# A change to a kernel

A Trainium2 kernel in Tile for eight cores. Each change is traced through the code before it is run; then its result is given, and at the end why.

## The inputs

From the reference program:

~~~python
kernel_name = 'mk_prb_d1_jaxref_r8_7a5701'
~~~

The reference program's inputs, by name, type and shape, before any split over the cores:

~~~text
L0_attn_x: bfloat16 [16, 512, 128]
L0_attn_Wqkv: bfloat16 [128, 384]
L0_attn_bqkv: bfloat16 [384]
L0_attn_Wout: bfloat16 [128, 128]
L0_attn_bout: bfloat16 [128]
L0_ffn_router_w1: bfloat16 [128, 128]
L0_ffn_router_w2: bfloat16 [128, 16]
L0_ffn_w1: bfloat16 [16, 128, 256]
L0_ffn_w2: bfloat16 [16, 128, 256]
L0_ffn_w3: bfloat16 [16, 256, 128]
~~~

## The kernel

This version passes the check below. Lines that stand in the diff are not repeated here, as marked.

~~~python
from contextlib import ExitStack
import ml_dtypes
import numpy as np
import concourse.bass as bass
from concourse import mybir
BF = mybir.dt.bfloat16
F32 = mybir.dt.float32
F16 = mybir.dt.float16
U32 = mybir.dt.uint32
ACT = mybir.ActivationFunctionType
ALU = mybir.AluOpType
AX = mybir.AxisListType
PSUM = bass.MemoryType.PSUM
def input_shard_spec():
    return {"L0_attn_x": (("core_a", "core_b", "hbm"), None, None)}
def _rope_table():
    theta = 10000.0 ** (-np.arange(0, 8, 2, dtype=np.float32) / 8)
# ... lines 18 to 24 stand in the diff
    wqkv, bqkv = ins["L0_attn_Wqkv"], ins["L0_attn_bqkv"]
    wout, bout = ins["L0_attn_Wout"], ins["L0_attn_bout"]
    rw1, rw2 = ins["L0_ffn_router_w1"], ins["L0_ffn_router_w2"]
    w1, w2, w3 = ins["L0_ffn_w1"], ins["L0_ffn_w2"], ins["L0_ffn_w3"]
    d_rope = nc.inline_tensor(_rope_table(), name="rope")
    d_id32 = nc.inline_tensor(np.eye(128, dtype=np.float32), name="id32")
    d_id16 = nc.inline_tensor(np.eye(128).astype(ml_dtypes.bfloat16), name="id16")
    d_iotap = nc.inline_tensor(
        (np.arange(128)[:, None] + 128 * np.arange(4)[None, :]).astype(np.float32), name="iotap")
    d_top = nc.dram_tensor("top_scratch", [2, 64, 32], F32)
    d_iota = nc.inline_tensor(
        np.broadcast_to(np.arange(512), (128, 512)).astype(np.float16).copy(), name="iota")
    with ExitStack() as es:
# ... lines 38 to 71 stand in the diff
        for q in range(2):
            s = slice(8 * q, 8 * q + 8)
            nc.sync.dma_start(out=w1_sb[:, s, :], in_=w1[s, :, :].rearrange("e d f -> d e f"))
# ... lines 75 to 88 stand in the diff
        def pads(b):
            nc.gpsimd.memset(qaug[b][:, :, :, 24:32], 0.0)
# ... lines 91 to 137 stand in the diff
        xh = [const.tile([128, 512], BF, name=f"xh{b}") for b in range(2)]
# ... lines 139 to 163 stand in the diff
        def st_b(b, t):
            pq = pq_of[b, t]
            tr = work.tile([128, 2, 16, 8], F32, name="trope", tag="trope")
# ... lines 167 to 192 stand in the diff
                    aug[:, t, 4 * hg:4 * hg + 4, :].rearrange("p n s -> p (n s)"), id16[:])
            d = dst[:, :, 128 * t:128 * t + 128]
            if b == 0 and which == 0:
                nc.vector.tensor_copy(d, pt[:])
# ... lines 197 to 253 stand in the diff
            rl = work.tile([128, 2, 4, 1], F32, name="rl", tag="rl")
            nc.vector.reciprocal(rl[:], po[:, :, :, 8:9])
            nc.vector.tensor_tensor(
                attn[b][:, 2 * qh:2 * qh + 2, 32 * hg:32 * hg + 32].rearrange(
                    "p i (g d) -> p i g d", d=8),
                po[:, :, :, 0:8], rl[:].to_broadcast([128, 2, 4, 8]), ALU.mult)
        NEG = -3.0e38
        logits = const.tile([64, 512], F32, name="logits")
        top = const.tile([64, 2, 32], F32, name="top")
        sinfo = const.tile([128, 2, 8], F32, name="sinfo")
        irow = const.tile([128, 2, 512], F32, name="irow")
        sel = const.tile([128, 8, 512], BF, name="sel")
        selT = const.tile([128, 8, 512], BF, name="selT")
        xgT = const.tile([128, 2, 16, 32], BF, name="xgT")
# ... lines 268 to 286 stand in the diff
            nc.scalar.copy(logits[:], pl[:])
        idx = const.tile([64, 32], U32, name="idx")
        tv = const.tile([64, 32], F32, name="tv")
        nm = const.tile([64, 1], F32, name="nm")
        z = const.tile([64, 2], F32, name="z")
        ev = const.tile([64, 32], F32, name="ev")
        cur = {0: logits}
        def topk(r, part):
            s = slice(8 * r, 8 * r + 8)
            if part == 0:
                nc.vector.max(tv[:, s], cur[r][:])
                if r == 0:
                    nc.vector.tensor_scalar(nm[:], tv[:, 0:1], -1.0, None, ALU.mult)
                    junk = work.tile([64, 512], BF, name="junk", tag="junk")
                    nc.scalar.activation(junk[:], logits[:], ACT.Exp, bias=nm[:],
                                         accum_out=z[:, 0:1])
            elif part == 1:
                nc.vector.max_index(idx[:, s], tv[:, s], cur[r][:])
            else:
                cur[r + 1] = work.tile([64, 512], F32, name="lg", tag="lg")
# ... lines 307 to 345 stand in the diff
                        nc.tensor.matmul(
                            pg[:, wi, e, c, :].rearrange("p (b s) -> p b s", b=2),
# ... lines 348 to 391 stand in the diff
                st_a(0, t)
            if 1 <= t < 5:
                st_b(0, t - 1)
                st_c(0, t - 1)
# ... lines 396 to 405 stand in the diff
        LAG = 3
# ... lines 407 to 467 stand in the diff
~~~

## The check

Each version is built for the chip and then run in the instruction-level simulator with its race detector on. The run must end, and the outputs must be finite and agree with the reference within bounds. A version can fail by a data race, a semaphore race, a deadlock, NaN or inf, wrong values, a read of memory that it has not written, or a refusal by the build. The simulator fills memory that was never written with NaN and refuses most reads of bytes that still belong to an earlier tile. Tile gives a tile its slot at its first write; tiles of one tag take their slots in the order in which the code first writes them, while other ready work may be reordered; a deadlock over slots is found when the kernel is built.

## Change 1, to the kernel above

~~~diff
--- before.py
+++ after.py
@@ -18,7 +18,7 @@
     freqs = np.arange(512, dtype=np.float32)[:, None] * theta[None, :]
     emb = np.concatenate([np.sin(freqs), np.cos(freqs)], axis=-1)
     both = np.stack([emb / np.sqrt(8.0), emb], axis=1).astype(np.float32)
-    return np.ascontiguousarray(both.reshape(4, 128, 2, 8).transpose(1, 0, 2, 3))
+    return np.ascontiguousarray(both.reshape(128, 4, 2, 8))
 def kernel(tc, ins, outs):
     nc = tc.nc
     x, out = ins["L0_attn_x"], outs[0]
@@ -38,34 +38,37 @@
         const = es.enter_context(tc.tile_pool(name="const", bufs=1))
         work = es.enter_context(tc.tile_pool(name="work", bufs=2))
         ps_s = es.enter_context(tc.tile_pool(name="ps_s", bufs=2, space=PSUM))
-        ps_t = es.enter_context(tc.tile_pool(name="ps_t", bufs=2, space=PSUM))
-        ps_m = es.enter_context(tc.tile_pool(name="ps_m", bufs=2, space=PSUM))
+        ps_t = es.enter_context(tc.tile_pool(name="ps_t", bufs=3, space=PSUM))
+        ps_v = es.enter_context(tc.tile_pool(name="ps_v", bufs=1, space=PSUM))
+        man = es.enter_context(tc.manual_schedule(engines={
+            mybir.EngineType.PE, mybir.EngineType.Activation, mybir.EngineType.DVE,
+            mybir.EngineType.Pool}))
         x_sb = const.tile([128, 8, 128], BF, name="x_sb")
-        xr = x[:, :, :].rearrange("b (t p) d -> p b t d", p=128)
-        for b in range(2):
-            nc.sync.dma_start(out=x_sb[:, 4 * b:4 * b + 4, :], in_=xr[:, b])
-        wq_sb = const.tile([128, 384], BF, name="wq_sb")
-        nc.scalar.dma_start(out=wq_sb[:], in_=wqkv[:, :])
-        bq_sb = const.tile([1, 384], BF, name="bq_sb")
-        nc.scalar.dma_start(out=bq_sb[:], in_=bqkv[:].unsqueeze(0))
+        xr = x[:, :, :].rearrange("b (p t) d -> p b t d", t=4)
+        w_hi = const.tile([128, 384], BF, name="w_hi")
+        bias = const.tile([128, 384], BF, name="bias")
         rope = const.tile([128, 4, 2, 8], F32, name="rope_sb")
+        id32 = const.tile([128, 128], F32, name="id32_sb")
+        id16 = const.tile([128, 128], BF, name="id16_sb")
+        nc.sync.dma_start(out=x_sb[:, 0:4, :], in_=xr[:, 0])
+        nc.scalar.dma_start(out=w_hi[:], in_=wqkv[:, :])
+        nc.scalar.dma_start(out=bias[0:1, :], in_=bqkv[:].unsqueeze(0))
+        nc.sync.dma_start(out=id32[:], in_=d_id32[:, :])
         nc.scalar.dma_start(out=rope[:], in_=d_rope[:, :, :, :])
-        id32 = const.tile([128, 128], F32, name="id32_sb")
-        nc.sync.dma_start(out=id32[:], in_=d_id32[:, :])
-        id16 = const.tile([128, 128], BF, name="id16_sb")
         nc.sync.dma_start(out=id16[:], in_=d_id16[:, :])
-        iota = const.tile([128, 512], F16, name="iota_sb")
-        nc.sync.dma_start(out=iota[:], in_=d_iota[:, :])
+        nc.sync.dma_start(out=x_sb[:, 4:8, :], in_=xr[:, 1])
+        rw1_b = const.tile([128, 128], BF, name="rw1_b")
+        nc.sync.dma_start(out=rw1_b[:], in_=rw1[:, :])
+        rw2_b = const.tile([128, 16], BF, name="rw2_b")
+        nc.sync.dma_start(out=rw2_b[:], in_=rw2[:, :])
         iotap = const.tile([128, 4], F32, name="iotap_sb")
         nc.sync.dma_start(out=iotap[:], in_=d_iotap[:, :])
         wo_sb = const.tile([128, 128], BF, name="wo_sb")
         nc.sync.dma_start(out=wo_sb[:], in_=wout[:, :])
         bo_sb = const.tile([128, 128], BF, name="bo_sb")
         nc.sync.dma_start(out=bo_sb[:], in_=bout[:].partition_broadcast(128))
-        rw1_b = const.tile([128, 128], BF, name="rw1_b")
-        nc.sync.dma_start(out=rw1_b[:], in_=rw1[:, :])
-        rw2_b = const.tile([128, 16], BF, name="rw2_b")
-        nc.sync.dma_start(out=rw2_b[:], in_=rw2[:, :])
+        iota = const.tile([128, 512], F16, name="iota_sb")
+        nc.sync.dma_start(out=iota[:], in_=d_iota[:, :])
         w1_sb = const.tile([128, 16, 256], BF, name="w1_sb")
         w2_sb = const.tile([128, 16, 256], BF, name="w2_sb")
         w3_sb = const.tile([128, 16, 2, 128], BF, name="w3_sb")
@@ -75,14 +78,13 @@
             nc.sync.dma_start(out=w2_sb[:, s, :], in_=w2[s, :, :].rearrange("e d f -> d e f"))
             nc.sync.dma_start(out=w3_sb[:, s, :, :],
                               in_=w3[s, :, :].rearrange("e (c f) d -> f e c d", f=128))
-        eps = const.tile([128, 1], F32, name="eps")
-        nc.vector.memset(eps[:], 1e-5)
+        warm = const.tile([128, 512], BF, name="warm")
+        nc.vector.memset(warm[:], 0.0)
         ones = const.tile([128, 128], BF, name="ones")
         nc.vector.memset(ones[:], 1.0)
-        warm = const.tile([128, 512], BF, name="warm")
-        nc.vector.memset(warm[:], 0.0)
-        bias = const.tile([128, 384], BF, name="bias")
-        nc.gpsimd.memset(bias[:], 0.0)
+        nc.vector.memset(bias[32:33, :], 0.0)
+        dumA = const.tile([128, 1], F32, name="dumA")
+        nc.scalar.activation(dumA[:], ones[:, 0:1], ACT.Exp)
         qaug = [const.tile([128, 4, 16, 32], BF, name=f"qaug{b}") for b in range(2)]
         kaug = [const.tile([128, 4, 16, 32], BF, name=f"kaug{b}") for b in range(2)]
         vaug = [const.tile([128, 4, 16, 32], BF, name=f"vaug{b}") for b in range(2)]
@@ -91,47 +93,37 @@
             nc.gpsimd.memset(kaug[b][:, :, :, 24:32], 1.0)
             nc.gpsimd.memset(vaug[b][:, :, :, 8:32], 1.0)
         pads(0)
-        man = es.enter_context(tc.manual_schedule(engines={
-            mybir.EngineType.PE, mybir.EngineType.Activation, mybir.EngineType.DVE}))
-        for _ in range(18):
-            pw = ps_m.tile([128, 512], F32, name="p_w", tag="m")
-            nc.tensor.matmul(pw[:, 0:384], lhsT=ones[:], rhs=warm[:, 0:384], start=True, stop=True)
-        w_hi = const.tile([128, 384], BF, name="w_hi")
-        w_lo = const.tile([128, 256], BF, name="w_lo")
-        w_eff = const.tile([128, 256], F32, name="w_eff")
-        b_eff = const.tile([1, 256], F32, name="b_eff")
-        b_lo = const.tile([1, 256], BF, name="b_lo")
-        def rotfold(src, dst):
+        for _ in range(14):
+            pw = ps_t.tile([128, 512], F32, name="p_w", tag="t")
+            nc.tensor.matmul(pw[:, 0:384], lhsT=warm[:, 0:128], rhs=warm[:, 0:384],
+                             start=True, stop=True)
+        w_rot = const.tile([128, 256], BF, name="w_rot")
+        def rotate(src, dst):
             s3 = src[:, 0:256].rearrange("p (h d) -> p h d", d=8)
-            d3 = dst[:].rearrange("p (h d) -> p h d", d=8)
-            nc.gpsimd.tensor_sub(d3[:, :, 0:4], s3[:, :, 0:4], s3[:, :, 1::2])
-            nc.gpsimd.tensor_add(d3[:, :, 4:8], s3[:, :, 4:8], s3[:, :, 0::2])
-        rotfold(wq_sb, w_eff)
-        rotfold(bq_sb, b_eff)
-        nc.gpsimd.tensor_copy(w_hi[:, 0:256], w_eff[:])
-        nc.gpsimd.tensor_copy(w_hi[:, 256:384], wq_sb[:, 256:384])
-        nc.gpsimd.tensor_sub(w_lo[:], w_eff[:], w_hi[:, 0:256])
-        nc.gpsimd.tensor_copy(bias[0:1, 0:256], b_eff[:])
-        nc.gpsimd.tensor_copy(bias[0:1, 256:384], bq_sb[:, 256:384])
-        nc.gpsimd.tensor_sub(b_lo[:], b_eff[:], bias[0:1, 0:256])
-        nc.gpsimd.tensor_copy(bias[32:33, 0:256], b_lo[:])
+            d3 = dst[:, 0:256].rearrange("p (h d) -> p h d", d=8)
+            nc.gpsimd.tensor_scalar(d3[:, :, 0:4], s3[:, :, 1::2], -1.0, None, ALU.mult)
+            nc.gpsimd.tensor_copy(d3[:, :, 4:8], s3[:, :, 0::2])
+        rotate(w_hi, w_rot)
+        rotate(bias[0:1, :], bias[32:33, :])
+        bias2 = bias
         stats = const.tile([128, 8, 6], F32, name="stats")
         mv = const.tile([128, 8, 2], F32, name="mv")
-        std = const.tile([128, 8], F32, name="std")
         rstd = const.tile([128, 8], F32, name="rstd")
+        ve = const.tile([128, 8], F32, name="ve")
+        mhalf = const.tile([128, 4], F32, name="mhalf")
+        nc.vector.memset(mhalf[:], -0.5)
         xn = const.tile([128, 8, 128], F32, name="xn")
         xnb = const.tile([128, 8, 128], BF, name="xnb")
         xres = const.tile([128, 8, 128], F32, name="xres")
         def ln_stats(b):
+            s = slice(4 * b, 4 * b + 4)
             for t in range(4 * b, 4 * b + 4):
                 nc.vector.bn_stats(stats[:, t, :], x_sb[:, t, :])
             for t in range(4 * b, 4 * b + 4):
                 nc.vector.bn_aggr(mv[:, t, :], stats[:, t, :])
-            s = slice(4 * b, 4 * b + 4)
-            nc.scalar.activation(std[:, s], mv[:, s, 1], ACT.Sqrt, bias=eps[:])
+            nc.gpsimd.tensor_scalar(ve[:, s], mv[:, s, 1], 1e-5, None, ALU.add)
+            nc.gpsimd.tensor_tensor(rstd[:, s], ve[:, s], mhalf[:], ALU.pow)
         def ln_apply(b, eng):
-            s = slice(4 * b, 4 * b + 4)
-            nc.vector.reciprocal(rstd[:, s], std[:, s])
             for t in range(4 * b, 4 * b + 4):
                 eng.tensor_scalar(xn[:, t, :], x_sb[:, t, :], mv[:, t, 0:1],
                                   rstd[:, t:t + 1], ALU.subtract, ALU.mult)
@@ -139,25 +131,39 @@
         xl = [const.tile([128, 512], BF, name=f"xl{b}") for b in range(2)]
         qT = [const.tile([128, 4, 512], BF, name=f"qT{b}") for b in range(2)]
         kT = [const.tile([128, 4, 512], BF, name=f"kT{b}") for b in range(2)]
-        pool_ps = {0: (ps_t, "t"), 1: (ps_m, "m")}
+        def tps(name, shape=(128, 512), dt=F32):
+            return ps_t.tile(list(shape), dt, name=name, tag="t")
+        def sps(name):
+            return ps_s.tile([128, 2, 512], F32, name=name, tag="s")
         def xpose_x(b):
-            p = ps_m.tile([128, 512], F32, name="p_xnT", tag="m")
-            for t in range(4):
-                nc.tensor.transpose(p[:, 128 * t:128 * t + 128], xn[:, 4 * b + t, :], id32[:])
-            for u in range(2):
-                s = slice(256 * u, 256 * u + 256)
-                nc.scalar.copy(xh[b][:, s], p[:, s])
-                nc.vector.tensor_tensor(xl[b][:, s], p[:, s], xh[b][:, s], ALU.subtract)
+            if b == 0:
+                pp = sps("p_xnT")
+                for u in range(2):
+                    p = pp[:, u, 0:256]
+                    for t in range(2):
+                        nc.tensor.transpose(p[:, 128 * t:128 * t + 128], xn[:, 2 * u + t, :], id32[:])
+                    s = slice(256 * u, 256 * u + 256)
+                    nc.scalar.copy(xh[b][:, s], p)
+                    nc.vector.tensor_tensor(xl[b][:, s], p, xh[b][:, s], ALU.subtract)
+            else:
+                p = tps("p_xnT")
+                for t in range(4):
+                    nc.tensor.transpose(p[:, 128 * t:128 * t + 128], xn[:, 4 + t, :], id32[:])
+                xf = work.tile([128, 512], F32, name="xf", tag="xf")
+                nc.scalar.copy(xh[b][:], p[:])
+                nc.scalar.copy(xf[:], p[:])
+                nc.gpsimd.tensor_sub(xl[b][:], xf[:], xh[b][:])
         pq_of, tr_of = {}, {}
         def st_a(b, t):
-            if b == 0:
-                pq = ps_s.tile([128, 2, 512], F32, name="p_qkv", tag="s")[:, 0, 0:384]
-            else:
-                pq = ps_m.tile([128, 512], F32, name="p_qkv", tag="m")[:, 0:384]
+            pq = sps("p_qkv")[:, 0, 0:384]
             ts = slice(128 * t, 128 * t + 128)
-            nc.tensor.matmul(pq, lhsT=ones[:], rhs=bias[:], start=True, stop=False)
+            nc.tensor.matmul(pq, lhsT=ones[0:1, :], rhs=bias[0:1, :], start=True, stop=False)
             nc.tensor.matmul(pq, lhsT=xh[b][:, ts], rhs=w_hi[:], start=False, stop=False)
-            nc.tensor.matmul(pq[:, 0:256], lhsT=xh[b][:, ts], rhs=w_lo[:], start=False, stop=False,
+            nc.tensor.matmul(pq[:, 0:256], lhsT=ones[32:33, :], rhs=bias[32:33, 0:256], start=False,
+                             stop=False, skip_group_check=True)
+            nc.tensor.matmul(pq[:, 0:256], lhsT=xh[b][:, ts], rhs=w_rot[:], start=False, stop=False,
+                             skip_group_check=True)
+            nc.tensor.matmul(pq[:, 0:256], lhsT=xl[b][:, ts], rhs=w_rot[:], start=False, stop=False,
                              skip_group_check=True)
             nc.tensor.matmul(pq, lhsT=xl[b][:, ts], rhs=w_hi[:], start=False, stop=True)
             pq_of[b, t] = pq
@@ -167,26 +173,30 @@
             nc.vector.tensor_tensor(
                 tr[:], pq[:, 0:256].rearrange("p (q h d) -> p q h d", q=2, d=8),
                 rope[:, t, :, :].unsqueeze(2).to_broadcast([128, 2, 16, 8]), ALU.mult)
-            nc.scalar.copy(vaug[b][:, t, :, 0:8],
-                           pq[:, 256:384].rearrange("p (h d) -> p h d", d=8))
+            vs = pq[:, 256:384].rearrange("p (h d) -> p h d", d=8)
+            if b == 0:
+                nc.scalar.copy(vaug[b][:, t, :, 0:8], vs)
+            else:
+                nc.vector.tensor_copy(vaug[b][:, t, :, 0:8], vs)
             tr_of[b, t] = tr
         def st_c(b, t):
             tr = tr_of[b, t]
             qa, ka = qaug[b][:, t], kaug[b][:, t]
-            nc.scalar.copy(qa[:, :, 0:16].rearrange("p n (r d) -> p n r d", d=8),
-                           tr[:, 0].unsqueeze(2).to_broadcast([128, 16, 2, 8]))
+            qd = qa[:, :, 0:16].rearrange("p n (r d) -> p n r d", d=8)
+            qs = tr[:, 0].unsqueeze(2).to_broadcast([128, 16, 2, 8])
             kd = ka[:, :, 0:32].rearrange("p n (r d) -> p n r d", d=16)[:, :, :, 0:8]
             ks = tr[:, 1].unsqueeze(2).to_broadcast([128, 16, 2, 8])
             if b == 0:
                 nc.vector.tensor_copy(kd, ks)
+                nc.scalar.copy(qd, qs)
             else:
-                nc.scalar.copy(kd, ks)
+                nc.gpsimd.tensor_copy(kd, ks)
+                nc.gpsimd.tensor_copy(qd, qs)
             nc.gpsimd.tensor_sub(ka[:, :, 8:16], tr[:, 1], ka[:, :, 0:8])
             nc.gpsimd.tensor_sub(qa[:, :, 16:24], tr[:, 0], qa[:, :, 0:8])
         def st_d(b, t, which):
-            pool, tag = pool_ps[b]
             aug, dst = ((kaug[b], kT[b]), (qaug[b], qT[b]))[which]
-            pt = pool.tile([128, 4, 128], BF, name="p_tr", tag=tag)
+            pt = tps("p_tr", (128, 4, 128), BF)
             for hg in range(4):
                 nc.tensor.transpose(
                     pt[:, hg, :],
@@ -197,57 +207,53 @@
             else:
                 nc.scalar.copy(d, pt[:])
         blocks = [(b, qh, hg) for b in range(2) for qh in range(2) for hg in range(4)]
-        ngm_of, pT_of, pv_of, oT_of = {}, {}, {}, {}
+        pT_of, pv_of, oT_of, qm_of = {}, {}, {}, {}
         def smax(k, i, gp):
             b, qh, hg = blocks[k]
-            if (i, gp) == (0, 0):
-                ngm_of[k] = work.tile([128, 2, 4], BF, name="ngm", tag="ngm")
             qs = 256 * qh + 128 * i
-            ps = ps_s.tile([128, 2, 512], F32, name="p_s", tag="s")
+            ps = sps("p_s")
             for j in range(2):
                 r = slice(64 * gp + 32 * j, 64 * gp + 32 * j + 24)
                 nc.tensor.matmul(ps[:, j, :], lhsT=qT[b][r, hg, qs:qs + 128],
                                  rhs=kT[b][r, hg, :], start=True, stop=True)
-            nc.vector.tensor_reduce(ngm_of[k][:, i, 2 * gp:2 * gp + 2], ps[:], AX.X, ALU.max,
+            h0 = 4 * hg + 2 * gp
+            nc.vector.tensor_reduce(qaug[b][:, 2 * qh + i, h0:h0 + 2, 24], ps[:], AX.X, ALU.max,
                                     negate=True)
-        def mrows(k):
+        def qmax(k):
             b, qh, hg = blocks[k]
-            pm = ps_m.tile([4, 256], BF, name="p_m", tag="m")
+            pm = tps("p_m", (128, 256), BF)
             for i in range(2):
-                nc.tensor.transpose(pm[:, 128 * i:128 * i + 128], ngm_of[k][:, i, :], id16[:])
-            mrow = work.tile([4, 256], BF, name="mrow", tag="mrow")
-            nc.scalar.copy(mrow[:], pm[:])
-            for g in range(4):
-                nc.sync.dma_start(
-                    out=qT[b][32 * g + 24:32 * g + 25, hg, 256 * qh:256 * qh + 256],
-                    in_=mrow[g:g + 1, :])
+                nc.tensor.transpose(
+                    pm[:, 128 * i:128 * i + 128],
+                    qaug[b][:, 2 * qh + i, 4 * hg:4 * hg + 4, :].rearrange("p n s -> p (n s)"), id16[:])
+            qm_of[k] = work.tile([128, 256], BF, name="qm", tag="qm")
+            nc.scalar.copy(qm_of[k][:], pm[:])
         attn = [const.tile([128, 4, 128], BF, name=f"attn{b}") for b in range(2)]
         def expo(k, kk, g):
             b, qh, hg = blocks[k]
             if (kk, g) == (0, 0):
                 pT_of[k] = work.tile([128, 4, 4, 256], BF, name="pT", tag="pT")
             r = slice(32 * g, 32 * g + 25)
-            st = ps_t.tile([128, 2, 256], F32, name="p_st", tag="t")
+            st = tps("p_st", (128, 2, 256))
             for j in range(2):
                 kt = 2 * kk + j
                 nc.tensor.matmul(st[:, j, :], lhsT=kT[b][r, hg, 128 * kt:128 * kt + 128],
-                                 rhs=qT[b][r, hg, 256 * qh:256 * qh + 256], start=True, stop=True)
+                                 rhs=qm_of[k][r, :], start=True, stop=True)
             nc.scalar.activation(pT_of[k][:, g, 2 * kk:2 * kk + 2, :], st[:], ACT.Exp)
-        def pvmm(k):
+        def pvmm(k, kt):
             b, qh, hg = blocks[k]
-            pv = ps_m.tile([128, 256], F32, name="p_pv", tag="m")
-            pv_of[k] = pv
-            for kt in range(4):
-                for g in range(4):
-                    nc.tensor.matmul(pv[32 * g:32 * g + 32, :],
-                                     lhsT=vaug[b][:, kt, 4 * hg + g, :],
-                                     rhs=pT_of[k][:, g, kt, :], start=kt == 0, stop=kt == 3)
-        def oevac(k):
-            oT_of[k] = work.tile([128, 256], F32, name="oT", tag="oT")
-            nc.scalar.copy(oT_of[k][:], pv_of[k][:])
+            if kt == 0:
+                pv_of[k] = ps_v.tile([128, 256], F32, name="p_pv", tag="v")
+            for g in range(4):
+                nc.tensor.matmul(pv_of[k][32 * g:32 * g + 32, :],
+                                 lhsT=vaug[b][:, kt, 4 * hg + g, :],
+                                 rhs=pT_of[k][:, g, kt, :], start=kt == 0, stop=kt == 3)
+            if kt == 3:
+                oT_of[k] = work.tile([128, 256], F32, name="oT", tag="oT")
+                nc.scalar.copy(oT_of[k][:], pv_of[k][:])
         def onorm(k):
             b, qh, hg = blocks[k]
-            po = ps_m.tile([128, 2, 4, 32], F32, name="p_o", tag="m")
+            po = sps("p_o")[:, 0, 0:256].rearrange("p (i g s) -> p i g s", i=2, g=4)
             for i in range(2):
                 nc.tensor.transpose(po[:, i].rearrange("p g s -> p (g s)"),
                                     oT_of[k][:, 128 * i:128 * i + 128], id32[:])
@@ -268,19 +274,20 @@
         eo = const.tile([128, 8, 128], BF, name="eo")
         hT = const.tile([128, 16, 2, 2, 32], BF, name="hT")
         rw2_f = const.tile([128, 32], F32, name="rw2_f")
-        nc.gpsimd.memset(rw2_f[:], 0.0)
-        nc.gpsimd.tensor_scalar(rw2_f[:, 0:16], rw2_b[:], 0.5, 0.0, ALU.mult, ALU.add)
         hid = {}
         def router1(b):
-            ph = ps_m.tile([128, 512], F32, name="p_h", tag="m")
+            ph = tps("p_h")
             nc.tensor.matmul(ph[:], lhsT=rw1_b[:], rhs=xh[b][:], start=True, stop=False)
             nc.tensor.matmul(ph[:], lhsT=rw1_b[:], rhs=xl[b][:], start=False, stop=True)
             th = work.tile([128, 512], F32, name="th", tag="th")
             nc.scalar.activation(th[:], ph[:], ACT.Tanh, scale=0.5)
+            hf = work.tile([128, 512], F32, name="xf", tag="xf")
+            nc.scalar.copy(hf[:], ph[:])
             hid[b] = work.tile([128, 512], F32, name="hid", tag="hid")
-            nc.vector.scalar_tensor_tensor(hid[b][:], th[:], 1.0, ph[:], ALU.add, ALU.mult)
+            nc.gpsimd.tensor_mul(th[:], th[:], hf[:])
+            nc.gpsimd.tensor_add(hid[b][:], th[:], hf[:])
         def router2():
-            pl = ps_m.tile([64, 512], F32, name="p_l", tag="m")
+            pl = tps("p_l", (64, 512))
             for b in range(2):
                 nc.tensor.matmul(pl[32 * b:32 * b + 32, :], lhsT=rw2_f[:], rhs=hid[b][:],
                                  start=True, stop=True)
@@ -307,39 +314,39 @@
                 nc.vector.match_replace(cur[r + 1][:], tv[:, s], cur[r][:], NEG)
         def topw():
             nc.scalar.activation(ev[:], tv[:], ACT.Exp, bias=nm[:], accum_out=z[:, 1:2])
+            nc.gpsimd.tensor_copy(top[:, 0, :], idx[:])
+        def topw2():
             den = work.tile([64, 2], F32, name="den", tag="den")
             nc.vector.scalar_tensor_tensor(den[:, 0:1], z[:, 0:1], 1e-9, z[:, 1:2],
                                            ALU.mult, ALU.add)
             nc.vector.reciprocal(den[:, 1:2], den[:, 0:1])
-            nc.gpsimd.tensor_copy(top[:, 0, :], idx[:])
             nc.vector.tensor_scalar(top[:, 1, :], ev[:], den[:, 1:2], 0.5, ALU.mult, ALU.mult)
             nc.sync.dma_start(out=d_top[:, :, :].rearrange("c p s -> p c s"), in_=top[:])
             for b in range(2):
                 nc.sync.dma_start(
                     out=irow[:, b, :],
                     in_=d_top[0, 32 * b:32 * b + 16, :].flatten().partition_broadcast(128))
+            for b in range(2):
                 for c in range(2):
                     nc.sync.dma_start(
                         out=sinfo[:, c, 4 * b:4 * b + 4],
                         in_=d_top[c, 32 * b:32 * b + 16, :].flatten().rearrange("(j p) -> p j", p=128),
                         allow_slow_non_contiguous=True)
-        def onehots():
-            for b in range(2):
-                for t in range(4):
-                    nc.gpsimd.tensor_scalar(selT[:, 4 * b + t, :], irow[:, b, :],
-                                            iotap[:, t:t + 1], None, ALU.is_equal)
-            for j in range(8):
-                nc.gpsimd.tensor_scalar(sel[:, j, :], iota[:], sinfo[:, 0, j:j + 1], None,
-                                        ALU.is_equal)
+        def mk_selT(b):
+            for t in range(4):
+                nc.gpsimd.tensor_scalar(selT[:, 4 * b + t, :], irow[:, b, :],
+                                        iotap[:, t:t + 1], None, ALU.is_equal)
+        def mk_sel(j):
+            nc.gpsimd.tensor_scalar(sel[:, j, :], iota[:], sinfo[:, 0, j:j + 1], None,
+                                    ALU.is_equal)
         def dispatch(b):
-            px = ps_m.tile([128, 512], F32, name="p_xg", tag="m")
+            px = tps("p_xg")
             for t in range(4):
                 nc.tensor.matmul(px[:], lhsT=xnb[:, 4 * b + t, :], rhs=selT[:, 4 * b + t, :],
                                  start=t == 0, stop=t == 3)
             nc.scalar.copy(xgT[:, b].rearrange("p e s -> p (e s)"), px[:])
-        pg_of, th_of = {}, {}
         def ffn_in(e2):
-            pg = ps_m.tile([128, 2, 2, 2, 64], F32, name="p_g", tag="m")
+            pg = tps("p_g", (128, 2, 2, 2, 64))
             for e in range(2):
                 for c in range(2):
                     for wi, w in enumerate((w1_sb, w2_sb)):
@@ -348,44 +355,63 @@
                             lhsT=w[:, 2 * e2 + e, 128 * c:128 * c + 128],
                             rhs=xgT[:, :, 2 * e2 + e, :], start=True, stop=True)
             th = work.tile([128, 256], F32, name="fth", tag="fth")
-            gate = pg[:, 0].rearrange("p e c n -> p (e c n)")
-            val = pg[:, 1].rearrange("p e c n -> p (e c n)")
-            nc.scalar.activation(th[:], gate, ACT.Tanh, scale=0.5)
-            u = work.tile([128, 256], F32, name="fu", tag="fu")
-            nc.vector.scalar_tensor_tensor(u[:], th[:], 1.0, gate, ALU.add, ALU.mult)
-            nc.vector.tensor_tensor(
-                hT[:, 2 * e2:2 * e2 + 2].rearrange("p e c b s -> p (e c b s)"), u[:], val, ALU.mult)
-        def ffn_out(j):
-            b, e4 = j // 4, j % 4
-            pe = ps_m.tile([128, 128], F32, name="p_eo", tag="m")
-            for c in range(2):
-                for el in range(4):
-                    e = 4 * e4 + el
-                    nc.tensor.matmul(pe[32 * el:32 * el + 32, :], lhsT=hT[:, e, c, b, :],
-                                     rhs=w3_sb[:, e, c, :], start=c == 0, stop=c == 1)
-            nc.scalar.activation(eo[:, j, :], pe[:], ACT.Copy, scale=sinfo[:, 1, j:j + 1])
-        y = const.tile([128, 8, 128], BF, name="y")
-        aT_of = {}
-        def final_a(b, qh):
-            pa = ps_m.tile([128, 256], BF, name="p_at", tag="m")
+            nc.scalar.activation(th[:], pg[:, 0].rearrange("p e c n -> p (e c n)"), ACT.Tanh, scale=0.5)
+            gv = work.tile([128, 2, 256], F32, name="fgv", tag="fgv")
+            nc.scalar.copy(gv[:], pg[:].rearrange("p w e c n -> p w (e c n)"))
+            m = work.tile([128, 2, 256], F32, name="fm", tag="fm")
+            nc.gpsimd.tensor_mul(m[:, 0], gv[:, 0], gv[:, 1])
+            nc.gpsimd.tensor_mul(m[:, 1], m[:, 0], th[:])
+            nc.gpsimd.tensor_add(hT[:, 2 * e2:2 * e2 + 2].rearrange("p e c b s -> p (e c b s)"),
+                                 m[:, 0], m[:, 1])
+        def ffn_out(j0):
+            pe = tps("p_eo", (128, 2, 128))
+            for jj in range(2):
+                b, e4 = (j0 + jj) // 4, (j0 + jj) % 4
+                for c in range(2):
+                    for el in range(4):
+                        e = 4 * e4 + el
+                        nc.tensor.matmul(pe[32 * el:32 * el + 32, jj, :], lhsT=hT[:, e, c, b, :],
+                                         rhs=w3_sb[:, e, c, :], start=c == 0, stop=c == 1)
+            for jj in range(2):
+                j = j0 + jj
+                nc.scalar.activation(eo[:, j, :], pe[:, jj], ACT.Copy, scale=sinfo[:, 1, j:j + 1])
+        units = [(b, qh) for b in range(2) for qh in range(2)]
+        y = {u: const.tile([128, 256], BF, name=f"y{u[0]}{u[1]}") for u in units}
+        every = {u: const.tile([128, 8, 256], BF, name=f"every{u[0]}{u[1]}") for u in units}
+        aT_of, cc_of = {}, {}
+        def open_cc():
+            cc_of[0] = es.enter_context(tc.collective(
+                replica_groups=[list(range(8))], shared_outs=[every[u][:] for u in units], sems=4))
+        def final_a(u):
+            b, qh = u
+            pa = tps("p_at", (128, 256), BF)
             for i in range(2):
                 nc.tensor.transpose(pa[:, 128 * i:128 * i + 128], attn[b][:, 2 * qh + i, :], id16[:])
-            aT_of[b, qh] = work.tile([128, 256], BF, name="aT", tag="aT")
-            nc.scalar.copy(aT_of[b, qh][:], pa[:])
-        def final_b(b, qh):
-            pf = ps_m.tile([128, 2, 128], F32, name="p_f", tag="m")
+            aT_of[u] = work.tile([128, 256], BF, name="aT", tag="aT")
+            nc.scalar.copy(aT_of[u][:], pa[:])
+        def final_b(u):
+            b, qh = u
+            pf = sps("p_f")[:, 0, 0:256].rearrange("p (i d) -> p i d", i=2)
             for i in range(2):
                 q0 = 256 * qh + 128 * i
                 for j in range(4):
                     nc.tensor.matmul(pf[:, i, :], lhsT=sel[:, 4 * b + j, q0:q0 + 128],
                                      rhs=eo[:, 4 * b + j, :], start=j == 0, stop=False)
-                nc.tensor.matmul(pf[:, i, :], lhsT=aT_of[b, qh][:, 128 * i:128 * i + 128],
+                nc.tensor.matmul(pf[:, i, :], lhsT=aT_of[u][:, 128 * i:128 * i + 128],
                                  rhs=wo_sb[:], start=False, stop=True)
             t0 = 4 * b + 2 * qh
-            nc.vector.tensor_tensor(y[:, t0:t0 + 2, :], pf[:], xres[:, t0:t0 + 2, :], ALU.add)
+            nc.vector.tensor_tensor(y[u][:].rearrange("p (i d) -> p i d", i=2), pf,
+                                    xres[:, t0:t0 + 2, :], ALU.add)
+            cc, n = cc_of[0], 2 * b + qh
+            inc = cc.remote_dma_broadcast_einops(every[u][:], y[u][:], remote_sem=cc.sems[n],
+                                                 repeat="R p f -> S p R f")
+            cc.wait_inc(cc.sems[n], inc, acquire=[every[u][:]])
+            nc.sync.dma_start(
+                out=out[:, :, :].rearrange("(r b) (p t) d -> b p r (t d)", b=2, t=4)[
+                    b, :, :, 256 * qh:256 * qh + 256],
+                in_=every[u][:])
         ln_stats(0)
         ln_apply(0, nc.vector)
-        ln_stats(1)
         xpose_x(0)
         for t in range(7):
             if t < 4:
@@ -396,10 +422,11 @@
             if 2 <= t < 6:
                 st_d(0, t - 2, 0)
                 st_d(0, t - 2, 1)
-        for t in range(8):
-            nc.gpsimd.tensor_copy(xnb[:, t, :], xn[:, t, :]) if t < 4 else None
+        def rw2_prep():
+            nc.gpsimd.memset(rw2_f[:], 0.0)
+            nc.gpsimd.tensor_scalar(rw2_f[:, 0:16], rw2_b[:], 0.5, 0.0, ALU.mult, ALU.add)
         def late_pool():
-            for t in range(4, 8):
+            for t in range(8):
                 nc.gpsimd.tensor_copy(xnb[:, t, :], xn[:, t, :])
             for t in range(8):
                 nc.gpsimd.tensor_add(xres[:, t, :], x_sb[:, t, :], bo_sb[:])
@@ -407,61 +434,60 @@
         extra = {}
         def at(step, fn, *args):
             extra.setdefault(step, []).append(lambda: fn(*args))
-        at(0, pads, 1)
+        at(0, ln_stats, 1)
         at(0, ln_apply, 1, nc.gpsimd)
-        at(2, xpose_x, 1)
+        at(0, rw2_prep)
+        at(1, router1, 0)
+        at(3, xpose_x, 1)
+        at(3, pads, 1)
+        at(5, router1, 1)
+        at(8, router2)
         for t in range(4):
-            at(4 + 2 * t, st_a, 1, t)
-            at(5 + 2 * t, st_b, 1, t)
-            at(5 + 2 * t, st_c, 1, t)
-            at(7 + 2 * t, st_d, 1, t, 0)
-            at(8 + 2 * t, st_d, 1, t, 1)
-        at(3, router1, 0)
-        at(6, router1, 1)
-        at(9, late_pool)
-        at(9, router2)
+            at(6 + 3 * t, st_a, 1, t)
+            at(6 + 3 * t, st_b, 1, t)
+            at(6 + 3 * t, st_c, 1, t)
+            at(9 + 3 * t, st_d, 1, t, 0)
+            at(10 + 3 * t, st_d, 1, t, 1)
+        at(14, open_cc)
+        at(18, late_pool)
         s = 10
         for r in range(4):
             for part in range(3 if r < 3 else 2):
-                at(s // 1, topk, r, part)
+                at(s, topk, r, part)
                 s += 1
-        at(21, topw)
-        at(23, onehots)
-        at(36, dispatch, 0)
-        at(37, dispatch, 1)
+        at(s, topw)
+        at(s + 2, topw2)
+        at(25, mk_selT, 0)
+        at(25, mk_selT, 1)
+        at(35, dispatch, 0)
+        at(36, dispatch, 1)
         for e2 in range(8):
-            at(39 + e2, ffn_in, e2)
+            at(38 + int(1.5 * e2), ffn_in, e2)
         for j in range(8):
-            at(48 + j, ffn_out, j)
-        at(55, final_a, 0, 0)
-        at(56, final_a, 0, 1)
-        at(57, final_b, 0, 0)
-        at(58, final_b, 0, 1)
-        at(60, final_a, 1, 0)
-        at(62, final_b, 1, 0)
+            at(46 + j, mk_sel, j)
+        for j in range(4):
+            at(50 + j, ffn_out, 2 * j)
+        at(54, final_a, (0, 0))
+        at(55, final_b, (0, 0))
+        at(56, final_a, (0, 1))
+        at(57, final_b, (0, 1))
+        BASE = 4 + LAG
+        at(4 * 11 + BASE + 8, final_a, (1, 0))
+        at(4 * 11 + BASE + 9, final_b, (1, 0))
         for k in range(16):
-            at(4 * k + 4, mrows, k)
-            at(4 * k + 4 + LAG + 5, pvmm, k)
-            at(4 * k + 4 + LAG + 5, oevac, k)
-            at(4 * k + 4 + LAG + 7, onorm, k)
-        at(4 * 15 + 4 + LAG + 8, final_a, 1, 1)
-        at(4 * 15 + 4 + LAG + 9, final_b, 1, 1)
-        for d in range(64 + LAG + 14):
+            at(4 * k + 5, qmax, k)
+            for kt in range(4):
+                at(4 * k + BASE + 2 + kt, pvmm, k, kt)
+            at(4 * k + BASE + 6, onorm, k)
+        at(4 * 15 + BASE + 7, final_a, (1, 1))
+        at(4 * 15 + BASE + 8, final_b, (1, 1))
+        for d in range(64 + BASE + 8):
             if d < 64:
                 smax(d // 4, (d % 4) // 2, d % 2)
-            e = d - 4 - LAG
+            e = d - BASE
             if 0 <= e < 64:
                 for c in range(2):
                     n = 2 * (e % 4) + c
                     expo(e // 4, n // 4, n % 4)
             for fn in extra.get(d, ()):
                 fn()
-        every = const.tile([128, 8, 1024], BF, name="every")
-        yf = y[:].rearrange("p t d -> p (t d)")
-        with tc.collective(replica_groups=[list(range(8))], shared_outs=[every[:]], sems=1) as cc:
-            (recv,) = cc.sems
-            inc = cc.remote_dma_broadcast_einops(every[:], yf, remote_sem=recv, repeat="R p f -> S p R f")
-            cc.wait_inc(recv, inc, acquire=[every[:]])
-        nc.sync.dma_start(
-            out=out[:, :, :].rearrange("(r b) (t p) d -> p r (b t) d", r=8, p=128),
-            in_=every[:].rearrange("p r (n d) -> p r n d", d=128))
~~~

### Trace

1. The hunks, in order.
 - Rope table: token index becomes 4p+t.
 - Pools and loads: `ps_m` removed, `ps_t` 3 buffers, `ps_v` 1; manual order now includes Pool and opens earlier; `x` loaded as `(p t)`; weights go directly into `w_hi` and `bias[0:1]`.
 - Constants: `bias` row 32, `dumA`, warm-up on tag "t".
 - Folding: `w_rot` and bias row 32 replace `w_eff`/`w_lo`; rstd by `ALU.pow` on Pool.
 - `xpose_x`, `st_a` to `st_d`: new PSUM tags, six matmuls per group, more Pool copies.
 - `smax`/`qmax`: the negated maximum goes into `qaug` column 24, with no row DMAs.
 - `expo`, `pvmm`, `onorm`; router, top-k, FFN; four-unit broadcast `every[u]`, `cc.sems[n]`; new step table.

2. PSUM space. `sps` is [128,2,512] F32, 4 KiB, two banks, with 2 buffers: 4 banks. `ps_t` takes 3 and `ps_v` 1. The total is 8 of 8. `p_g` is 2·2·2·64·4 = 2048 bytes, one bank. Space closes.

3. Token permutation. `xr` puts token 4p+t at [p, t]. The rope reshape `both.reshape(128, 4, 2, 8)` gives the same pair. `xh` column 128t+p is then a position, and logits and indices are in positions. `iotap` holds p+128t, which selects `xnb[:, 4b+t]` at partition p; `iota` compared with `sinfo` gives columns `q0 = 256*qh + 128*i`, tile t = 2qh+i. The output view `(p t) d -> b p r (t d)` sliced at 256qh covers t = 2qh and 2qh+1, matching `y[u]` as (i d). The mapping is consistent.

4. Folded weights. The old result was s[0:4]−s[1::2] and s[4:8]+s[0::2]. `rotate` writes −s[1::2] into 0:4 and s[0::2] into 4:8, both exact in bf16. `st_a` sums xh·w_hi, xh·w_rot, xl·w_rot, xl·w_hi and both bias rows, so the value is the same. The `start=True` bias matmul covers all 384 columns and 128 partitions, so later matmuls add.

5. Does `bias` expose unwritten rows? Only rows 0 and 32 are written, and only `bias[0:1]` and `bias[32:33, 0:256]` are read. Row 32 is memset on Vector, then `rotate` fills 0:256 on Pool; Tile tracks the overlap. Pool moving partition 0 to 32 is a form the old code had (`tensor_copy(bias[32:33...], b_lo[:])`). Closed.

6. Do the K=1 matmuls at rows 0 and 32 collide in one bank? The Trainium skill's PSUM page warns that two TensorE writes from different row tiles of one tiling mode into one bank × quadrant raise a collision. The issue order here is row 0, then `xh` with K=128, then row 32, then K=128 again. A full-height matmul using every row group stands between the two row tiles, and PE is in manual order. They are therefore never neighbours. The pair in `smax` writes `ps[:, 0]` and `ps[:, 1]`, separate banks; the pair in `expo` shares one row group. This is a residual risk, not a found fault.

7. LayerNorm on Pool. `ve`, `mhalf` and `rstd` are SBUF, and `mhalf` is memset before `ln_stats(0)`. The result is (var+1e-5)^−0.5, equal to the old reciprocal of a square root. The printed lines do not establish whether the builder accepts pow there; the Trainium skill does not say.

8. Does Pool touch PSUM? `xpose_x(1)` copies to `xf` first, `router1` to `hf`, `ffn_in` to `gv`; `kd`/`qd` read `tr`, which is SBUF. No PSUM operand reaches Pool. `router1` computes th·hf+hf, and `ffn_in` computes g·v+g·v·th, both unchanged algebra.

9. Slots of "s", 2 buffers. `xpose_x(0)` takes the first and `st_a(0,0)` the second. `st_a(0,1)` needs the first, whose readers precede it. At t=2, `st_a(0,2)` needs the slot of `st_a(0,0)`, whose `st_b` reader was issued at t=1. For b=1, `st_a` and `st_b` are consecutive. `smax`, `p_o` and `p_f` finish their reads within their own function. No cycle.

10. Slots of "t" and "v". Every `tps` tile is consumed in the function that makes it; the 14 warm-up tiles have no reader. `pv(k)` opens at 4k+9 and is evacuated at 4k+12; `pv(k+1)` opens at 4k+13. One buffer suffices.

11. The maximum path. Block k's `smax` runs at steps 4k to 4k+3 and writes `qaug[b][:, 2qh+i, h0:h0+2, 24]`. `pads` has zeroed 24:32 (b=1 at step 3, before block 8 at step 32). `qmax(k)` at 4k+5 transposes the 32-wide slots, so row 32g+24 carries −max and `kaug` column 24 is 1.0. `qm(k)` is last read at 4k+10, and `qm(k+2)` is written at 4k+13. Block 15: smax 60–63, qmax 65, expo 67–70. The earlier `st_d` transposes of `qaug` have column 24 zero, but `smax` reads 24 rows only.

12. P·V timing. `expo` completes kk=0 at 4k+8 and kk=1 at 4k+10. `pvmm` kt=0..3 runs at 4k+9..4k+12, so kt=2 at 4k+11 follows kk=1. Each g owns a quadrant, so its `start` leaves the other three alone. `pT(k+2)` opens at 4k+15, after 4k+12.

13. Late order. Top-k ends at 20, `topw` 21, `topw2` 23, selections 25, dispatch 35–36, `ffn_in` 38–48, `ffn_out` 50–53, `mk_sel` 46–53, `final_b((0,0))` 55. For (1,0), `onorm(11)` is at 57 and `final_a` at 59. For (1,1), `onorm(15)` is at 73, `final_a` at 74, `final_b` at 75; the loop runs to 78. No reader comes before its writer.

14. SBUF growth. The four `every` tiles total 16 KiB, as the old one did. `xf`, `fgv` and `fm` add 12 KiB, partly repaid by `fu`, `w_eff` and `w_lo`. The visible tiles come to roughly 175 KiB against about 208, so there is room.

15. The collective. Each unit has its own `y[u]`, `every[u]` and `cc.sems[n]` with n = 2b+qh = 0..3, each used once. Could a later broadcast satisfy an earlier wait? The semaphores differ. Could one overwrite data still being read? The destinations differ and no `y[u]` is rewritten. Each wait follows its own broadcast, and all cores issue units in one order: (0,0), (0,1), (1,0), (1,1). It is opened at step 14 before any send and closed by `es` before the manual schedule. How long an open collective may span other work is builder behaviour that is not printed.

16. Weighing. No fault was established. The riskiest new accesses are the K=1 matmul at row 32 into the group's bank, closed by the K=128 `xh` matmul between it and the row-0 one, and the long-open collective, closed by separate semaphores and buffers. Pow on Pool remains an acceptance risk. The forecast is a pass.

Verdict before the run: it passes the check (chance of passing: 71 in 100).

### Result

The version failed with a data race.

~~~text
concourse.bass_interp.WorkerRaceCondition: Worker process crashed during simulation: 1 (exit code 1), 2 (exit code 1), 3 (exit code 1), 4 (exit code 1), 5 (exit code 1), 6 (exit code 1), 7 (exit code 1), 8 (exit code 1)
Worker 1 raised bass_rust.PsumBankConflict: PSUM bank conflict (core 0): PE WRITE(p_qkv_259) and the earlier PE WRITE(p_qkv_259) both use PSUM bank 2, partitions 0-31, and nothing orders them: the earlier instruction is PE instruction #34 and engine PE is only synchronized with PE instructions through #30. PSUM collision: two Tensor Engine matmuls from different row tiles (stationary operands at SBUF partitions 0 and 32, tiling mode 32x128) write the same PSUM bank quadrant (partitions 0-127 and 0-127) without ordering. The PE array runs different row tiles of one tiling mode concurrently; on  [cut]
Prior Instruction I-260 :  PE Matmult wait:S[DMAHW2_88]>=16 out=[dt.float32@p_qkv_259_set:[[1024, 128], [1, 384]]] in=[dt.bfloat16@bias_113_set:[[384, 1], [1, 384]], dt.bfloat16@ones_147_set:[[128, 1], [1, 128]]] start_tensor_calc=True stop_tensor_calc=False tile_size=(32, 128) tile_position=(0, 0) ldweights=False  layer=timed_kernel
Current Instruction I-262 :  PE Matmult out=[dt.float32@p_qkv_259_set:[[1024, 128], [1, 256]]] in=[dt.bfloat16@bias_113_set+12288:[[384, 1], [1, 256]], dt.bfloat16@ones_147_set+4096:[[128, 1], [1, 128]]] start_tensor_calc=False stop_tensor_calc=False tile_size=(32, 128) tile_position=(32, 0) ldweights=False  layer=timed_kernel
Prior Instruction Traceback:
File "kernel.py", line 418, in kernel
st_a(0, t)
File "kernel.py", line 160, in st_a
nc.tensor.matmul(pq, lhsT=ones[0:1, :], rhs=bias[0:1, :], start=True, stop=False)
~~~

## Trying a fix

Step 6 raised this pair but dismissed it wrongly. I-260 is the bias matmul from `bias[0:1, :]`, at tile_position (0, 0). I-262 starts at `bias`+12288 = 32·384 and `ones`+4096 = 32·128, so it is the new `ones[32:33, :]` matmul at (32, 0). Both write `p_qkv` columns 0:256 on all partitions of bank 2. PE is synchronized with PE only through #30, the earlier write is #34, and the K=128 matmul between them, I-261, supplies no wait. The message is cut after "concurrently; on". A repair has to put both bias products on one row tile. A rotated bias at partition 0 does so and keeps the two K=1 matmuls. In `smax` the two row tiles have separate banks; in `expo` one bank sees one row tile, and reused slots wait for their readers.

~~~diff
--- before.py
+++ after.py
@@ -83,5 +83,5 @@
         ones = const.tile([128, 128], BF, name="ones")
         nc.vector.memset(ones[:], 1.0)
-        nc.vector.memset(bias[32:33, :], 0.0)
+        b_rot = const.tile([1, 256], BF, name="b_rot")
         dumA = const.tile([128, 1], F32, name="dumA")
         nc.scalar.activation(dumA[:], ones[:, 0:1], ACT.Exp)
@@ -105,5 +105,5 @@
             nc.gpsimd.tensor_copy(d3[:, :, 4:8], s3[:, :, 0::2])
         rotate(w_hi, w_rot)
-        rotate(bias[0:1, :], bias[32:33, :])
+        rotate(bias[0:1, :], b_rot)
         bias2 = bias
         stats = const.tile([128, 8, 6], F32, name="stats")
@@ -160,5 +160,5 @@
             nc.tensor.matmul(pq, lhsT=ones[0:1, :], rhs=bias[0:1, :], start=True, stop=False)
             nc.tensor.matmul(pq, lhsT=xh[b][:, ts], rhs=w_hi[:], start=False, stop=False)
-            nc.tensor.matmul(pq[:, 0:256], lhsT=ones[32:33, :], rhs=bias[32:33, 0:256], start=False,
+            nc.tensor.matmul(pq[:, 0:256], lhsT=ones[0:1, :], rhs=b_rot[:], start=False,
                              stop=False, skip_group_check=True)
             nc.tensor.matmul(pq[:, 0:256], lhsT=xh[b][:, ts], rhs=w_rot[:], start=False, stop=False,
~~~

Both K=1 matmuls now use row tile 0, where queue order suffices. `rotate` fills all 256 columns of `b_rot`, so the removed memset leaves nothing unwritten, and the sum is unchanged. The new tile costs 512 bytes per partition and no PSUM. The run stopped at the first `st_a`, so a later fault in the Pool-heavy schedule, the column-24 maximum path or the long-open collective may still be hidden. The trace's slot and order counts speak for a pass. Chance of passing: 77 in 100.

The patched version passed the check.

The pass confirms the repair: both one-row products of `st_a` now start at partition 0 and share one row tile, so queue order suffices. It cures the fault without an added wait. The try said that a repair has to put both bias products on one row tile; that is too strict, since one full-height product over both bias rows, as before the change, or a real wait between the two would also answer the message. It gives up only row 32 as the place of the rotated bias, for 512 bytes per partition. The printed code shows no second place to mend. The patched version was not run on a chip.

## Why change 1 failed

The deciding rule is in the Trainium skill's PSUM page: software must synchronize different row tiles that write one bank. Before the change, `lhsT=ones[:], rhs=bias[:]` read both bias rows in one full-height matmul, so no row tile was in use. The page reports PSUM_COLLISION on trn2 when such writes overlap. Whether the K=128 matmul keeps these two apart on a chip was not run.

The trace in hindsight. Step 6 is false. It named the pair and the rule, then closed them with "A full-height matmul using every row group stands between the two row tiles" and "They are therefore never neighbours". That assumed, unchecked, that adjacency in the queue is what matters. The printed `st_a` showed two one-row operands at partitions 0 and 32, one `pq` bank and no wait between them, and the rule it had just named asks for synchronization. Step 16 then repeated the false closure.

Step 6 also treats `smax` by separate banks and `expo` by a shared row group; those reasons match the code. Step 14's total of roughly 175 KiB is too low: the printed tiles, with the `work` tags at two buffers each, add up to about 187 KiB a partition, which is still under 208, so its conclusion stands. Step 7's doubt about pow on Pool is met by the patched version, which keeps those lines and passes.

To carry over. When a full-height matmul is cut to operands of a few rows, compare the start partitions of all short matmuls that write the same quadrant of one PSUM bank: different row tiles of one tiling mode need separate banks or a real synchronization, and a full-height matmul between them does not count as one for the checker. Operands that start in the same row tile need only queue order.
